# A change to a kernel

A Trainium2 kernel in Tile. Each change is traced through the code before it is run; then its result is given, and at the end why.

## The inputs

From the reference program:

~~~python
kernel_name = 'mk_gnn_resnorm_d4_gnn_r8_2c6a7d'
~~~

The reference program's inputs, by name, type and shape:

~~~text
x: float32 [12500, 32]
src: int32 [400000]
dst: int32 [400000]
edge_attr_2: float32 [400000, 2]
edge_attr_3: float32 [400000, 3]
edge_attr_5: float32 [400000, 5]
edge_weight: float32 [400000]
edge_weight1: float32 [400000, 1]
L0_gnn_W: float32 [6, 8, 8]
L1_gnn_weight: float32 [4, 4, 32, 32]
L2_gnn_g: float32 [32, 96]
L2_gnn_mu: float32 [3, 2]
L2_gnn_sigma: float32 [3, 2]
L2_gnn_root: float32 [32, 32]
L2_gnn_bias: float32 [32]
L3_gnn_w1: float32 [1, 64]
L3_gnn_b1: float32 [64]
L3_gnn_w2: float32 [64, 384]
L3_gnn_b2: float32 [384]
~~~

## The kernel

This version passes the check below. Parts that the changes do not touch are left out, as marked.

~~~python
import math
from contextlib import ExitStack, nullcontext
import concourse.bass as bass
import concourse.tile as tile
from concourse import mybir
from concourse.bass import ds
from concourse.masks import make_identity
from concourse._compat import with_exitstack
F32 = mybir.dt.float32
I32 = mybir.dt.int32
AF = mybir.ActivationFunctionType
ALU = mybir.AluOpType
AX = mybir.AxisListType
DVE = mybir.EngineType.DVE
SP = mybir.EngineType.SP
PSUM = bass.MemoryType.PSUM
DRAM = bass.MemoryType.DRAM
P = 128
F = 32
T = 5
G = 25
W = 64
U = 5
V = 16
EPS_LN = 1e-5
COMBOS = [(0, 0, 0), (0, 1, 1), (1, 0, 1), (1, 1, 0), (1, 1, 1), (2, 1, 1)]
def split(n):
    p = max(d for d in range(1, P + 1) if n % d == 0)
    return p, n // p
@with_exitstack
def kernel_body(
    ctx: ExitStack,
    tc: tile.TileContext,
    x_in: bass.AP,
# ... lines 35 to 41 left out
    w0: bass.AP,
    w1: bass.AP,
    l2_g: bass.AP,
    l2_mu: bass.AP,
    l2_sigma: bass.AP,
    l2_root: bass.AP,
    l2_bias: bass.AP,
    l3_w1: bass.AP,
# ... lines 50 to 55 left out
):
    nc = tc.nc
    N = x_in.shape[0]
    NG = src_t.shape[0]
    GT = G * T
    NS = NG * G
    SE = T * P
    PB, NB = split(N)
    PQ, RQ = split(NS)
    const = ctx.enter_context(tc.tile_pool(name="const", bufs=1))
    dram = ctx.enter_context(tc.tile_pool(name="dram", bufs=1, space=DRAM))
    ident = const.tile([P, P], F32, name="ident")
    make_identity(nc, ident)
    iota_s = const.tile([P, W], F32, name="iota_s")
# ... lines 70 to 72 left out
    psc = ctx.enter_context(tc.tile_pool(name="psc", bufs=1, space=PSUM))
    consts = psc.tile([P, W + P], F32, name="consts")
    iota_w, before_p = consts[:, 0:W], consts[:, W : W + P]
    nc.vector.tensor_copy(iota_w, iota_s)
    past = const.tile([P, 1], F32, name="past")
# ... lines 78 to 80 left out
    before = const.tile([P, P], F32, name="before")
# ... lines 82 to 92 left out
    eps_ln = const.tile([P, 1], F32, name="eps_ln")
    nc.vector.memset(eps_ln, EPS_LN)
    base_i = const.tile([1, NS], I32, name="base_i")
    src_all = const.tile([P, NG, GT], I32, name="src_all")
    rel_all = const.tile([P, NG, GT], F32, name="rel_all")
    wins_i = const.tile([1, NG], I32, name="wins_i")
    wide_i = const.tile([1, 1], I32, name="wide_i")
    nc.sync.dma_start(src_all, src_t.rearrange("n p g -> p n g"))
    with tc.tile_pool(name="pre", bufs=1) as pre:
        low_d = dram.tile([NS], F32, name="low_d")
        win_d = dram.tile([NS], I32, name="win_d")
        low = pre.tile([PQ, RQ], F32, name="low")
        low_i = pre.tile([PQ, RQ], I32, name="low_i")
        high_i = pre.tile([PQ, RQ], I32, name="high_i")
        dst_v = dst_n.rearrange("(q r e) -> q r e", r=RQ, e=SE)
        d_i = pre.tile([PQ, RQ, SE], I32, name="d_i")
# ... lines 109 to 112 left out
        span = pre.tile([PQ, RQ], I32, name="span")
        nc.vector.tensor_tensor(span, high_i, low_i, ALU.subtract)
        win = pre.tile([PQ, RQ], I32, name="win")
# ... lines 116 to 121 left out
        base_bc = pre.tile([P, NS], F32, name="base_bc")
        nc.sync.dma_start(base_bc, low_row.to_broadcast([P, NS]))
        nc.vector.tensor_copy(base_i, base_bc[0:1, :])
        dst_all = pre.tile([P, NG, GT], I32, name="dst_all")
# ... lines 126 to 132 left out
        win_row = pre.tile([1, NG, G], I32, name="win_row")
        nc.sync.dma_start(win_row, win_d.rearrange("(a n g) -> a n g", a=1, g=G))
        win_f = pre.tile([1, NG], F32, name="win_f")
        nc.vector.tensor_reduce(win_f, win_row, AX.X, ALU.max)
        nc.vector.tensor_scalar(wins_i, win_f, 1.0, None, op0=ALU.max)
        wide = pre.tile([1, 1], F32, name="wide")
        nc.vector.tensor_reduce(wide, win_f, AX.X, ALU.max)
        nc.vector.tensor_scalar(wide_i, wide, 1.0, None, op0=ALU.min)
    NT = NG * GT
    NM = N // 2
    PT, RT = split(NT)
    rel_d = dram.tile([NT * P], F32, name="rel_d")
    pair_d = dram.tile([NT], I32, name="pair_d")
    over_i = const.tile([1, 1], I32, name="over_i")
    more_i = const.tile([1, NG], I32, name="more_i")
    nid = const.tile([P, 2], F32, name="nid")
    with tc.tile_pool(name="pre1", bufs=1) as pre:
        mw_d = dram.tile([NT], F32, name="mw_d")
        t_i = pre.tile([PT, RT, P], I32, name="t_i")
        nc.sync.dma_start(t_i, dst_n.rearrange("(q r e) -> q r e", r=RT, e=P))
        pair = pre.tile([PT, RT], I32, name="pair")
        even = pre.tile([PT, RT], I32, name="even")
        top = pre.tile([PT, RT], I32, name="top")
        nc.vector.tensor_reduce(even, t_i, AX.X, ALU.min)
        nc.vector.tensor_reduce(top, t_i, AX.X, ALU.max)
        nc.vector.tensor_scalar(pair, even, 1, None, op0=ALU.logical_shift_right)
        nc.vector.tensor_scalar(even, pair, 1, None, op0=ALU.logical_shift_left)
        nc.sync.dma_start(pair_d.rearrange("(q r) -> q r", r=RT), pair)
        rel_p = pre.tile([PT, RT, P], F32, name="rel_p")
        nc.vector.tensor_tensor(
            rel_p, t_i, even[:, :, None].to_broadcast([PT, RT, P]), ALU.subtract
        )
        nc.sync.dma_start(rel_d.rearrange("(q r e) -> q r e", r=RT, e=P), rel_p)
        nc.vector.tensor_tensor(top, top, even, ALU.subtract)
        nc.vector.tensor_scalar(top, top, int(math.log2(V)), None, op0=ALU.logical_shift_right)
        mw = pre.tile([PT, RT], F32, name="mw")
        nc.vector.tensor_copy(mw, top)
        nc.sync.dma_start(mw_d.rearrange("(q r) -> q r", r=RT), mw)
        mw_row = pre.tile([1, NG, GT], F32, name="mw_row")
        nc.sync.dma_start(mw_row, mw_d.rearrange("(a n g) -> a n g", a=1, g=GT))
        more = pre.tile([1, NG], F32, name="more")
        nc.vector.tensor_reduce(more, mw_row, AX.X, ALU.max)
        over = pre.tile([1, 1], F32, name="over")
        nc.vector.tensor_reduce(over, more, AX.X, ALU.max)
        nc.vector.tensor_scalar(over_i, over, 1.0, None, op0=ALU.min)
        nc.vector.tensor_scalar(more_i, more, 1.0, None, op0=ALU.max)
        pid = pre.tile([P, 1], I32, name="pid")
        nc.gpsimd.iota(pid, pattern=[[0, 1]], base=0, channel_multiplier=1)
        nc.vector.tensor_scalar(pid, pid, 4, None, op0=ALU.logical_shift_right)
        for h in range(2):
            nc.vector.tensor_scalar(
                nid[:, h : h + 1], pid, 2.0, float(h), op0=ALU.mult, op1=ALU.add
            )
    wc0 = const.tile([P, 2, F], F32, name="wc0")
    wc1 = const.tile([F, 16, F], F32, name="wc1")
    nc.sync.dma_start(wc1, w1.rearrange("a b i o -> i (a b) o"))
    wc2 = const.tile([97, F + 1], F32, name="wc2")
    nc.vector.memset(wc2, 0.0)
    for k in range(3):
        nc.sync.dma_start(wc2[k * F : (k + 1) * F, 0:F], l2_g[:, k * F : (k + 1) * F])
    nc.vector.memset(wc2[96:97, F : F + 1], 1.0)
    root = const.tile([F, F], F32, name="root")
    nc.sync.dma_start(root, l2_root)
    bias_bc = const.tile([P, F], F32, name="bias_bc")
    nc.sync.dma_start(bias_bc, l2_bias.rearrange("(a o) -> a o", a=1).to_broadcast([P, F]))
    mu_bc = const.tile([P, 6], F32, name="mu_bc")
    nc.sync.dma_start(
        mu_bc, l2_mu.rearrange("k d -> (k d)").rearrange("(a o) -> a o", a=1).to_broadcast([P, 6])
    )
    isg_bc = const.tile([P, 6], F32, name="isg_bc")
# ... lines 203 to 206 left out
    nc.vector.tensor_tensor(isg_bc, isg_bc, isg_bc, ALU.mult)
    nc.vector.tensor_scalar(isg_bc, isg_bc, 1e-15, None, op0=ALU.add)
    nc.vector.reciprocal(isg_bc, isg_bc)
    hw = const.tile([P, 1], F32, name="hw")
    hb = const.tile([P, 1], F32, name="hb")
# ... lines 212 to 214 left out
    wr = const.tile([P, 4, 8, 16], F32, name="wr")
    b2r = const.tile([P, 4, 8, 16], F32, name="b2r")
    dists = [const.tile([P, 3, P], F32, name=f"dist{i}") for i in range(2)]
    for d in dists:
        nc.vector.memset(d, 0.0)
    wc3 = const.tile([80, F], F32, name="wc3")
    nc.vector.memset(wc3, 0.0)
    nc.sync.dma_start(wc3[0:8, 0:8], ident[0:8, 0:8])
    for f in range(3):
        nc.sync.dma_start(wc3[8 + 24 * f : 32 + 24 * f, 8:F], ident[0:24, 0:24])
    cent = const.tile([P, 4], F32, name="cent")
    for k in range(4):
        nc.vector.memset(cent[:, k : k + 1], -1.0 + 2.0 * k / 3.0)
    with (
        tc.tile_pool(name="wpre", bufs=1) as wpre,
        tc.tile_pool(name="wps", bufs=2, space=PSUM) as wps,
    ):
        rows = wpre.tile([8, 248], F32, name="rows")
        nc.sync.dma_start(rows, cg_rows)
        coef = wpre.tile([P, 2, 6, 3], F32, name="coef")
        nc.sync.dma_start(coef, cg_coef.rearrange("c p i k -> p c i k"))
        wm = wpre.tile([8, 6, 8], F32, name="wm")
        nc.sync.dma_start(wm, w0.rearrange("i m o -> m i o"))
        nc.vector.memset(wc0, 0.0)
        for c, n in ((0, 124), (1, 124)):
            pw = wps.tile([P, 6, 8], F32, name="pw")
# ... lines 241 to 247 left out
            we = wpre.tile([P, 6, 8], F32, name="we")
# ... lines 249 to 255 left out
        w2s = wpre.tile([P, 384], F32, name="w2s")
        b2s = wpre.tile([P, 384], F32, name="b2s")
# ... lines 258 to 262 left out
        ca = 0.5 / math.sqrt(math.pi)
        c0 = ca / math.sqrt(3.0)
        c1 = 1.0 / math.sqrt(8.0 * math.pi)
        c2 = 1.0 / math.sqrt(24.0 * math.pi)
        tmp = wpre.tile([P, 8, 8], F32, name="tmp")
        for w, r in ((w2s, wr), (b2s, b2r)):
# ... lines 269 to 274 left out
            nc.vector.scalar_tensor_tensor(
                r[:, 0, :, 8:16], r11[:, 0], n1 * c0, tmp, op0=ALU.mult, op1=ALU.add
            )
            nc.vector.tensor_scalar(tmp, r11[:, 2], -n1 * c2, None, op0=ALU.mult)
            for o in (1, 2):
                nc.vector.tensor_scalar(r[:, o, :, 0:8], r11[:, 1], n1 * c1, None, op0=ALU.mult)
                nc.vector.scalar_tensor_tensor(
                    r[:, o, :, 8:16], r11[:, 0], n1 * c0, tmp, op0=ALU.mult, op1=ALU.add
                )
            nc.vector.tensor_scalar(r[:, 3, :, 0:8], r00, n0 * ca, None, op0=ALU.mult)
            nc.vector.tensor_scalar(r[:, 3, :, 8:16], r01, n0 * ca, None, op0=ALU.mult)
    nodes = ctx.enter_context(tc.tile_pool(name="nodes", bufs=1))
    x_cur = nodes.tile([PB, NB, F], F32, name="x_cur")
    nc.sync.dma_start(x_cur, x_in.rearrange("(p c) f -> p c f", c=NB))
    src_c = nodes.tile([P, GT], I32, name="src_c")
    rel_c = nodes.tile([P, G, T], F32, name="rel_c")
    base_c = nodes.tile([1, G], I32, name="base_c")
    x_dram = [x_in, None] + [dram.tile([N, F], F32, name=f"x{i}") for i in (2, 3)]
    hot_d = dram.tile([NS, P, T, W], F32, name="hot_d")
    basis_d = dram.tile([NG, 16, GT, P], F32, name="basis_d")
    y_d = dram.tile([NM + 8, 16, 2 * F], F32, name="y_d")
    def edge_pass(layer, pools, acc, prepare, product, chunks, xg_psum=False):
        io, work, ps_agg, ps_x = pools
        nch = len(chunks)
        rows = chunks[0][1] - chunks[0][0]
        nc.vector.memset(acc, 0.0)
        def begin(i):
            src = io.tile([P, GT], I32, name="src")
            nc.vector.tensor_copy(src, src_all[:, ds(i, 1), :].rearrange("p a g -> p (a g)"))
            rel = io.tile([P, G, T], F32, name="rel")
            nc.vector.tensor_copy(
                rel.rearrange("p g t -> p (g t)"), rel_all[:, ds(i, 1), :].rearrange("p a g -> p (a g)")
            )
            base = io.tile([1, G], I32, name="base")
            nc.vector.tensor_copy(base, base_i[:, ds(i * G, G)])
            return src, rel, base, prepare(i)
        def gathered(s, begun):
            xg = work.tile([P, T, F], F32, name="xg", bufs=6)
            src = begun[0]
            for t in range(T):
                nc.gpsimd.indirect_dma_start(
                    out=xg[:, t, :],
                    out_offset=None,
                    in_=x_dram[layer],
                    in_offset=bass.IndirectOffsetOnAxis(
                        ap=src[:, s * T + t : s * T + t + 1], axis=0
                    ),
                )
            return xg
        def one_hot(i, s, begun, first):
            hot = work.tile([P, T, W], F32, name="hot", bufs=4)
            kept = hot_d[ds(i * G + s, 1)].rearrange("a p t w -> (a p) t w")
            if first and layer == 3:
                nc.sync.dma_start(hot, kept)
                return hot
            nc.vector.tensor_tensor(
                hot,
# ... lines 332 to 338 left out
        def aggregate(prod, hot):
            agg = ps_agg.tile([rows, nch, W], F32, name="agg")
            for c, (a, b) in enumerate(chunks):
                for t in range(T):
                    nc.tensor.matmul(
                        agg[:, c, :],
                        prod[:, t, a:b],
                        hot[:, t, :],
                        start=(t == 0),
                        stop=(t == T - 1),
                    )
            return agg
        def add_up(s, begun, agg, adds):
            with tc.issue_after(adds[-1].ins) if adds else nullcontext():
                at = nc.values_load(
                    begun[2][0:1, s : s + 1],
                    engines=[DVE],
                    min_val=0,
                    max_val=N,
                    skip_runtime_bounds_check_because="a target's index or N, by the min below",
                )
            cols = acc[:, :, ds(at, W)]
            adds.append(nc.vector.tensor_tensor(cols, cols, agg, ALU.add))
        def run(groups, first=True):
            adds = []
            for i, s, begun in groups:
                xg = gathered(s, begun)
                if xg_psum:
                    xp = ps_x.tile([P, T, F], F32, name="xp")
                    nc.scalar.copy(xp, xg)
                    xg = xp
                hot = one_hot(i, s, begun, first)
                prod = product(begun[3], i, s, xg)
                add_up(s, begun, aggregate(prod, hot), adds)
        def run_ahead(groups, first=True):
            front, radial, multiply, reduce = product
            groups = iter(groups)
            adds = []
            def begin_group(g):
                if g is None:
                    return None
                i, s, begun = g
                hot = one_hot(i, s, begun, first)
                st = front(begun[3], i, s, gathered(s, begun))
                return g, hot, st, radial(st)
# ... lines 384 to 396 left out
        def turns(j):
            begun = begin(j * U)
            for k in range(U):
                now = begun
                for s in range(G):
                    if s == G // 2 and k + 1 < U:
                        begun = begin(j * U + k + 1)
                    yield j * U + k, s, now
        with tc.For_i(0, NG // U, 1) as j:
            run(turns(j))
        wide = nc.values_load(
            wide_i[0:1, 0:1],
            min_val=0,
            max_val=1,
            skip_runtime_bounds_check_because="0 or 1, by the min above",
        )
        with tc.If(wide > 0):
            with tc.For_i(0, NG, 1) as i:
                src, rel, base, _ = begin(i)
                nc.vector.tensor_copy(rel_c, rel)
# ... lines 417 to 423 left out
                )
                with tc.For_i(0, n_win, 1):
                    nc.vector.tensor_scalar(rel_c, rel_c, float(W), None, op0=ALU.subtract)
                    nc.vector.tensor_scalar(
                        base_c, base_c, float(W), float(N), op0=ALU.add, op1=ALU.min
                    )
                    prep = prepare(i)
                    run([(i, s, (src_c, rel_c, base_c, prep)) for s in range(G)], first=False)
    def node_pass(layer, acc=None, weights=None):
        with (
            tc.tile_pool(name=f"np{layer}", bufs=1) as npool,
            tc.tile_pool(name=f"npb{layer}", bufs=2) as nbp,
            tc.tile_pool(name=f"nps{layer}", bufs=2, space=PSUM) as nps,
        ):
            rows = F + 1 if layer == 2 else F
            z = npool.tile([PB, NB, F], F32, name="z")
            if layer == 1:
                for t in range(T):
                    part = nbp.tile([PB, NB, F], F32, name="part")
                    nc.sync.dma_start(part, sums[t][0:N, :].rearrange("(p c) f -> p c f", c=NB))
                    nc.vector.tensor_tensor(z, z if t else x_cur, part, ALU.add)
            by = 10
            for b0 in range(0, 0 if layer == 1 else NB, by):
                pt = nps.tile([PB, by, rows], F32, name="pt")
                for c in range(by):
                    first = b0 + c
                    for ch, w in enumerate(weights):
                        nc.tensor.matmul(
                            pt[:, c, :],
                            acc[:, ch, first : first + (PB - 1) * NB + 1 : NB],
                            w,
                            start=(ch == 0),
                            stop=(ch == len(weights) - 1),
                        )
                zb, xb = z[:, b0 : b0 + by, :], x_cur[:, b0 : b0 + by, :]
                if layer != 2:
                    nc.vector.tensor_tensor(zb, xb, pt, ALU.add)
                    continue
                cnt = nbp.tile([PB, by, 1], F32, name="cnt")
                nc.vector.tensor_scalar(cnt, pt[:, :, F : F + 1], 1.0, None, op0=ALU.max)
                nc.vector.reciprocal(cnt, cnt)
                nc.vector.tensor_tensor(
                    zb, pt[:, :, 0:F], cnt.to_broadcast([PB, by, F]), ALU.mult
                )
                nc.vector.tensor_tensor(zb, zb, xb, ALU.add)
                nc.vector.tensor_tensor(
                    zb, zb, bias_bc[:PB, None, :].to_broadcast([PB, by, F]), ALU.add
                )
                pr = nps.tile([PB, by, F], F32, name="pr")
                for c in range(by):
                    px = nps.tile([F, PB], F32, name="px")
                    nc.tensor.transpose(px, xb[:, c, :], ident[:PB, :PB])
                    xT = nbp.tile([F, PB], F32, name="xT")
                    nc.scalar.copy(xT, px)
                    nc.tensor.matmul(pr[:, c, :], xT, root, start=True, stop=True)
                nc.vector.tensor_tensor(zb, zb, pr, ALU.add)
            m = npool.tile([PB, NB, 1], F32, name="m")
            nc.vector.tensor_reduce(m, z, AX.X, ALU.add)
            nc.vector.tensor_scalar(m, m, 1.0 / F, None, op0=ALU.mult)
            nc.vector.tensor_tensor(z, z, m.to_broadcast([PB, NB, F]), ALU.subtract)
            nc.vector.tensor_tensor(x_cur, z, z, ALU.mult)
            v = npool.tile([PB, NB, 1], F32, name="v")
            nc.vector.tensor_reduce(v, x_cur, AX.X, ALU.add)
            nc.scalar.activation(v, v, AF.Sqrt, bias=eps_ln[:PB], scale=1.0 / F)
            nc.vector.reciprocal(v, v)
            nc.vector.tensor_tensor(x_cur, z, v.to_broadcast([PB, NB, F]), ALU.mult)
            if layer:
                to = out if layer == 3 else x_dram[layer + 1]
                nc.sync.dma_start(to.rearrange("(p c) f -> p c f", c=NB), x_cur)
    def layer_pools(es, layer, agg_bufs=3, x_bufs=2):
        io = es.enter_context(tc.tile_pool(name=f"io{layer}", bufs=2))
        work = es.enter_context(tc.tile_pool(name=f"work{layer}", bufs=2))
        ps_agg = es.enter_context(tc.tile_pool(name=f"agg{layer}", bufs=agg_bufs, space=PSUM))
        ps_x = es.enter_context(tc.tile_pool(name=f"xp{layer}", bufs=x_bufs, space=PSUM)) if x_bufs else None
        return io, work, ps_agg, ps_x
    def sums_of(es, layer, rows, nch):
        pool = es.enter_context(tc.tile_pool(name=f"acc{layer}", bufs=1))
        return pool.tile([rows, nch, N + W], F32, name=f"acc{layer}")
    with ExitStack() as sums_es:
      acc0 = sums_of(sums_es, 0, 124, 2)
      with ExitStack() as es:
        pools = layer_pools(es, 0)
        io, work = pools[:2]
        ps_b = es.enter_context(tc.tile_pool(name="psb", bufs=1, space=PSUM))
        def basis_rows(i):
            u = io.tile([P, GT, 2], F32, name="u")
            nc.sync.dma_start(u, ea2_t[i])
            d = io.tile([P, GT * 2, 4], F32, name="d", bufs=1)
            nc.vector.tensor_tensor(
                d,
                u.rearrange("p e d -> p (e d)")[:, :, None].to_broadcast([P, GT * 2, 4]),
                cent[:, None, :].to_broadcast([P, GT * 2, 4]),
                ALU.subtract,
            )
            nc.scalar.activation(d, d, AF.Abs)
            nc.scalar.activation(d, d, AF.Relu, bias=1.0, scale=-1.5)
            d4 = d.rearrange("p (e d) k -> p e d k", d=2)
            basis = io.tile([P, GT * 16], F32, name="basis", bufs=1)
# ... lines 522 to 528 left out
            for b0 in range(0, GT, 32):
                pb = ps_b.tile([P, 4, P], F32, name="pb")
                bs = work.tile([P, 4, P], F32, name="bs", bufs=2)
                starts = range(b0, min(b0 + 32, GT), 8)
                nt = min(8, GT - starts[-1])
                for b, t0 in enumerate(starts):
                    n = min(8, GT - t0)
                    nc.tensor.transpose(
                        pb[: n * 16, b, :], basis[:, t0 * 16 : (t0 + n) * 16], ident
                    )
                if nt == 8:
                    nc.scalar.copy(bs[:, : len(starts)], pb[:, : len(starts)])
                else:
                    nc.scalar.copy(bs[:, : len(starts) - 1], pb[:, : len(starts) - 1])
                    nc.scalar.copy(bs[: nt * 16, len(starts) - 1], pb[: nt * 16, len(starts) - 1])
                for b, t0 in enumerate(starts):
                    n = min(8, GT - t0)
                    nc.sync.dma_start(rows_d[t0 : t0 + n], bs[: n * 16, b, :])
        def prepare0(i):
            sh = io.tile([P, GT, 9], F32, name="sh")
            nc.sync.dma_start(sh, sh_t[i])
            basis_rows(i)
            return sh
        def product0(sh, i, s, xg):
            prod = work.tile([P, T, 248], F32, name="prod")
# ... lines 554 to 565 left out
            )
            return prod
        edge_pass(0, pools, acc0, prepare0, product0, [(0, 124), (124, 248)], xg_psum=True)
      node_pass(0, acc0, [wc0[:124, 0, :], wc0[:124, 1, :]])
    sums = [dram.tile([N + P, F], F32, name=f"sums{t}") for t in range(T)]
    with ExitStack() as es:
        io = es.enter_context(tc.tile_pool(name="yio", bufs=2))
        ps_x = es.enter_context(tc.tile_pool(name="ypx", bufs=2, space=PSUM))
        ps_y = es.enter_context(tc.tile_pool(name="ypy", bufs=4, space=PSUM))
        zero = io.tile([P, NB * F], F32, name="zero", bufs=1)
        nc.vector.memset(zero, 0.0)
        for t in range(T):
            nc.sync.dma_start(sums[t][0:N, :].rearrange("(p c) f -> p (c f)", c=NB), zero[:PB])
            nc.sync.dma_start(sums[t][N : N + P, :], zero[:, 0:F])
        nc.sync.dma_start(y_d[NM : NM + 8].rearrange("m k f -> (m k) f"), zero[:, 0 : 2 * F])
        by = 4
        for b0 in range(0, NB, by):
            px = ps_x.tile([F, by, P], F32, name="px")
            for c in range(by):
                nc.tensor.transpose(px[:, c, :PB], x_cur[:, b0 + c, :], ident[:PB, :PB])
            xT = io.tile([F, by, P], F32, name="xT")
            nc.scalar.copy(xT[:, :, :PB], px[:, :, :PB])
            ys = io.tile([PB, by // 2, 16, 2, F], F32, name="ys")
            for c in range(by):
                y = ps_y.tile([PB, 16, F], F32, name="y")
                nc.tensor.matmul(
                    y.rearrange("p k o -> p (k o)"),
                    xT[:, c, :PB],
                    wc1.rearrange("i k o -> i (k o)"),
                    start=True,
                    stop=True,
                )
                copy = nc.scalar.copy if c % 2 else nc.vector.tensor_copy
                copy(ys[:, c // 2, :, c % 2, :], y)
            nc.sync.dma_start(
                y_d[0:NM].rearrange("(p q) k f -> p q (k f)", q=NB // 2)[
                    :, b0 // 2 : (b0 + by) // 2, :
                ],
                ys.rearrange("p q k h o -> p q (k h o)"),
            )
    with ExitStack() as es:
        io = es.enter_context(tc.tile_pool(name="io1", bufs=2))
        one = es.enter_context(tc.tile_pool(name="one1", bufs=1))
        work = es.enter_context(tc.tile_pool(name="work1", bufs=2))
        ps_e = es.enter_context(tc.tile_pool(name="pse", bufs=2, space=PSUM))
        ps_m = es.enter_context(tc.tile_pool(name="psm", bufs=2, space=PSUM))
        ps_s = es.enter_context(tc.tile_pool(name="pss", bufs=1, space=PSUM))
        ps_r = es.enter_context(tc.tile_pool(name="psr1", bufs=1, space=PSUM))
        def load_pairs(i, to):
            nc.sync.dma_start(to, pair_d[ds(i * GT, GT)].rearrange("(a t) -> a t", a=1))
        def turn1(i, pairs, ids):
            src_f = ps_s.tile([P, G, T], F32, name="src_f")
# ... lines 618 to 620 left out
            spare = io.tile([P, G, T], F32, name="spare")
            nc.vector.tensor_tensor(
                spare, past[:, None, :].to_broadcast([P, G, T]), src_f, ALU.subtract
            )
            for s in range(G):
                e0 = i * (G * SE) + s * SE
                def spread(of):
                    return of[ds(e0, SE)].rearrange("(a e) -> a e", a=1).to_broadcast([P, SE])
                bas = work.tile([P, T, P], F32, name="bas", bufs=3)
                nc.sync.dma_start(
# ... lines 631 to 635 left out
                rel = work.tile([P, T, P], F32, name="rel", bufs=3)
                nc.sync.dma_start(rel.rearrange("p t e -> p (t e)"), spread(rel_d))
                rel_p = ps_r.tile([P, T, P], F32, name="rel_p")
                nc.scalar.copy(rel_p, rel)
                bm = work.tile([P, 2, T, P], F32, name="bm")
                for h in range(2):
# ... lines 642 to 644 left out
                yw = work.tile([P, T, 2 * F], F32, name="yw", bufs=4)
# ... lines 646 to 656 left out
                pe = ps_e.tile([P, T, F], F32, name="pe")
# ... lines 658 to 666 left out
                msg = work.tile([P, T, F], F32, name="msg", bufs=3)
                nc.scalar.copy(msg, pe)
                row = work.tile([P, T, P], I32, name="row", bufs=3)
                nc.sync.dma_start(row.rearrange("p t e -> p (t e)"), spread(src_n))
                same = work.tile([P, T, P], F32, name="same", bufs=3)
# ... lines 672 to 674 left out
                dup = work.tile([P, T, P], F32, name="dup")
# ... lines 676 to 678 left out
                later = work.tile([P, T], F32, name="later")
                nc.vector.tensor_reduce(later, dup, AX.X, ALU.max)
                to_f = work.tile([P, T], F32, name="to_f")
                nc.vector.tensor_tensor(to_f, later, spare[:, s, :], ALU.mult)
                to = work.tile([P, T], I32, name="to", bufs=4)
                nc.vector.tensor_tensor(to, to_f, src_f[:, s, :], ALU.add)
                pm = ps_m.tile([P, T, F], F32, name="pm")
                for t in range(T):
                    nc.tensor.matmul(pm[:, t, :], same[:, t, :], msg[:, t, :], start=True, stop=True)
                add = work.tile([P, T, F], F32, name="add", bufs=4)
                nc.scalar.copy(add, pm)
                for t in range(T):
                    nc.gpsimd.indirect_dma_start(
                        out=sums[t],
                        out_offset=bass.IndirectOffsetOnAxis(ap=to[:, t : t + 1], axis=0),
                        in_=add[:, t, :],
                        in_offset=None,
                        compute_op=ALU.add,
                    )
        with tc.For_i(0, NG // U, 1) as j:
            for k in range(U):
                i = j * U + k
                pairs = io.tile([1, GT], I32, name="pairs")
                load_pairs(i, pairs)
                turn1(i, pairs, nid)
        over = nc.values_load(
            over_i[0:1, 0:1],
            min_val=0,
            max_val=1,
            skip_runtime_bounds_check_because="0 or 1, by the min above",
        )
        pairs_c = one.tile([1, GT], I32, name="pairs_c")
        nid_c = one.tile([P, 2], F32, name="nid_c")
        with tc.If(over > 0):
            with tc.For_i(0, NG, 1) as i:
                load_pairs(i, pairs_c)
                nc.vector.tensor_copy(nid_c, nid)
# ... lines 716 to 720 left out
                )
                with tc.For_i(0, n_more, 1):
                    nc.vector.tensor_scalar(
                        pairs_c, pairs_c, float(V // 2), float(NM), op0=ALU.add, op1=ALU.min
                    )
                    nc.vector.tensor_scalar(nid_c, nid_c, float(V), None, op0=ALU.add)
                    turn1(i, pairs_c, nid_c)
    node_pass(1)
    with ExitStack() as sums_es:
      acc2 = sums_of(sums_es, 2, 97, 1)
      with ExitStack() as es:
        pools = layer_pools(es, 2)
        io, work = pools[:2]
        one = es.enter_context(tc.tile_pool(name="one2", bufs=1))
        prods = [one.tile([P, T, 97], F32, name=f"prod{i}") for i in range(3)]
        for prod in prods:
            nc.vector.memset(prod[:, :, 96:97], 1.0)
        def prepare2(i):
            u = io.tile([P, GT, 2], F32, name="u")
            nc.sync.dma_start(u, ea2_t[i])
            d = io.tile([P, GT, 3, 2], F32, name="d")
            nc.vector.tensor_tensor(
                d,
                u[:, :, None, :].to_broadcast([P, GT, 3, 2]),
                mu_bc.rearrange("p (k d) -> p k d", d=2)[:, None, :, :].to_broadcast([P, GT, 3, 2]),
                ALU.subtract,
            )
            nc.vector.tensor_tensor(d, d, d, ALU.mult)
            nc.vector.tensor_tensor(
                d,
                d,
                isg_bc.rearrange("p (k d) -> p k d", d=2)[:, None, :, :].to_broadcast([P, GT, 3, 2]),
                ALU.mult,
            )
            gauss = io.tile([P, GT, 3], F32, name="gauss")
            nc.vector.tensor_reduce(gauss, d, AX.X, ALU.add)
            nc.scalar.activation(gauss, gauss, AF.Exp, scale=-0.5)
            return gauss
        def product2(gauss, i, s, xg):
            prod = prods[s % 3]
            nc.vector.tensor_tensor(
                prod[:, :, 0:96].rearrange("p t (k f) -> p t k f", f=F),
                gauss[:, s * T : (s + 1) * T, :, None].to_broadcast([P, T, 3, F]),
                xg[:, :, None, :].to_broadcast([P, T, 3, F]),
                ALU.mult,
            )
            return prod
        edge_pass(2, pools, acc2, prepare2, product2, [(0, 97)], xg_psum=True)
      node_pass(2, acc2, [wc2])
    with ExitStack() as sums_es:
      acc3 = sums_of(sums_es, 3, 80, 1)
      with ExitStack() as es:
        pools = layer_pools(es, 3, agg_bufs=1, x_bufs=0)
        io, work = pools[:2]
        ps_r = es.enter_context(tc.tile_pool(name="psr", bufs=3, space=PSUM))
        batches = [(t, min(t + 2, T)) for t in range(0, T, 2)]
        for _ in range(3):
            pr = ps_r.tile([P, 2, 512], F32, name="pr")
            for k in range(2):
                nc.tensor.matmul(
                    pr[:, k, :],
                    ident[0:64, :],
                    wr[0:64].rearrange("h o u j -> h (o u j)"),
                    start=True,
                    stop=True,
                )
        def prepare3(i):
            sh = io.tile([P, GT, 9], F32, name="sh")
            nc.sync.dma_start(sh, sh_t[i])
            rv = sh[:, :, 1:4]
            sq = io.tile([P, GT, 3], F32, name="sq", bufs=1)
            nc.vector.tensor_tensor(sq, rv, rv, ALU.mult)
            nr = io.tile([P, GT, 1], F32, name="nr", bufs=1)
            nc.vector.tensor_reduce(nr, sq, AX.X, ALU.add)
            nc.scalar.activation(nr, nr, AF.Sqrt)
            nc.vector.reciprocal(nr, nr)
            fr = io.tile([P, GT, 3, 3], F32, name="fr")
            e2, e1, q = (fr[:, :, k, :] for k in range(3))
            nc.vector.tensor_tensor(q[:, :, 0:2], rv[:, :, 1:3], nr.to_broadcast([P, GT, 2]), ALU.mult)
            nc.vector.tensor_tensor(q[:, :, 2:3], rv[:, :, 0:1], nr, ALU.mult)
            ns = io.tile([P, GT, 1], F32, name="ns", bufs=1)
            nc.vector.tensor_scalar(ns, q[:, :, 2:3], 0.0, -2.0, op0=ALU.is_ge, op1=ALU.mult)
            nc.vector.tensor_scalar(ns, ns, 1.0, None, op0=ALU.add)
            g = io.tile([P, GT, 1], F32, name="g", bufs=1)
            nc.vector.tensor_tensor(g, q[:, :, 2:3], ns, ALU.subtract)
            nc.vector.reciprocal(g, g)
            m = io.tile([P, GT, 3], F32, name="m", bufs=1)
            nc.vector.tensor_tensor(m[:, :, 0:2], q[:, :, 0:2], g.to_broadcast([P, GT, 2]), ALU.mult)
# ... lines 809 to 821 left out
        def front3(fr, i, s, xg):
# ... lines 823 to 830 left out
            h = work.tile([P, 3, P], F32, name="h", bufs=3)
# ... lines 832 to 834 left out
            tv = work.tile([P, T, 3, 8, 3], F32, name="tv")
# ... lines 836 to 839 left out
            fa = work.tile([P, T, 4, 16], F32, name="fa", bufs=3)
# ... lines 841 to 850 left out
        def radial3(st):
            h = st[0]
            prs = []
            for a, b in batches:
                pr = ps_r.tile([P, 2, 512], F32, name="pr")
# ... lines 856 to 870 left out
        def multiply3(st, prs):
            fa = st[2].rearrange("p t o j -> p (t o) j")
            big = work.tile([P, T * 4, 8, 16], F32, name="big")
            for (a, b), pr in zip(batches, prs):
                nc.vector.tensor_tensor(
                    big[:, a * 4 : b * 4],
                    pr[:, : b - a, :].rearrange("p t (o u j) -> p (t o) u j", u=8, j=16),
                    fa[:, a * 4 : b * 4, None, :].to_broadcast([P, (b - a) * 4, 8, 16]),
                    ALU.mult,
                )
            return big
        def reduce3(st, big):
            frs = st[1]
            msg = work.tile([P, T, 104], F32, name="msg", bufs=3)
# ... lines 885 to 917 left out
    def qmat(l):
        q = np.zeros((2 * l + 1, 2 * l + 1), dtype=np.complex128)
        for m in range(-l, 0):
            q[l + m, l + abs(m)] = 1 / np.sqrt(2)
            q[l + m, l - abs(m)] = -1j / np.sqrt(2)
        q[l, l] = 1.0
        for m in range(1, l + 1):
            q[l + m, l + abs(m)] = (-1) ** m / np.sqrt(2)
            q[l + m, l - abs(m)] = 1j * (-1) ** m / np.sqrt(2)
        return (-1j) ** l * q
# ... lines 928 to 936 left out
    rows = np.zeros((8, 248), np.float32)
# ... lines 938 to 942 left out
        rows[m, r] = 1.0
# ... lines 944 to 947 left out
def kernel(**inputs):
# ... lines 949 to 954 left out
    def by_tile(v):
        v = v.reshape(turns, G * T, P, *v.shape[1:])
        return np.ascontiguousarray(np.swapaxes(v, 1, 2))
    rows, coef = _layer0_tables()
# ... lines 959 to 985 left out
    args = [
        nc.dram_tensor(k, v.shape, mybir.dt.from_np(v.dtype), kind="ExternalInput").ap()
        for k, v in arrays.items()
    ]
    args.append(nc.dram_tensor("out_0", (n_nodes, F), F32, kind="ExternalOutput").ap())
# ... lines 991 to 995 left out
~~~

## The check

Each version is built for the chip and then run in the instruction-level simulator with its race detector on. The run must end, and the outputs must be finite and agree with the reference within bounds. A version can fail by a data race, a semaphore race, a deadlock, NaN or inf, wrong values, a read of memory that it has not written, or a refusal by the build. The simulator fills memory that was never written with NaN and refuses most reads of bytes that still belong to an earlier tile. Tile gives a tile its slot at its first write; tiles of one tag take their slots in the order in which the code first writes them, while other ready work may be reordered; a deadlock over slots is found when the kernel is built.

## Change 1, to the kernel above

~~~diff
--- before.py
+++ after.py
@@ -21,6 +21,8 @@
 G = 25
 W = 64
 U = 5
+Q = 4
+BN = 16
 V = 16
 EPS_LN = 1e-5
 COMBOS = [(0, 0, 0), (0, 1, 1), (1, 0, 1), (1, 1, 0), (1, 1, 1), (2, 1, 1)]
@@ -184,15 +186,15 @@
                 nid[:, h : h + 1], pid, 2.0, float(h), op0=ALU.mult, op1=ALU.add
             )
     wc0 = const.tile([P, 2, F], F32, name="wc0")
-    wc1 = const.tile([F, 16, F], F32, name="wc1")
-    nc.sync.dma_start(wc1, w1.rearrange("a b i o -> i (a b) o"))
-    wc2 = const.tile([97, F + 1], F32, name="wc2")
-    nc.vector.memset(wc2, 0.0)
+    wc1 = const.tile([Q * F, 16, F], F32, name="wc1")
+    root = const.tile([Q * F, Q * F], F32, name="root")
+    nc.vector.memset(root, 0.0)
+    for c in range(Q):
+        nc.scalar.dma_start(wc1[c * F : (c + 1) * F], w1.rearrange("a b i o -> i (a b) o"))
+        nc.scalar.dma_start(root[c * F : (c + 1) * F, c * F : (c + 1) * F], l2_root)
+    wc2 = const.tile([96, F], F32, name="wc2")
     for k in range(3):
-        nc.sync.dma_start(wc2[k * F : (k + 1) * F, 0:F], l2_g[:, k * F : (k + 1) * F])
-    nc.vector.memset(wc2[96:97, F : F + 1], 1.0)
-    root = const.tile([F, F], F32, name="root")
-    nc.sync.dma_start(root, l2_root)
+        nc.sync.dma_start(wc2[k * F : (k + 1) * F, :], l2_g[:, k * F : (k + 1) * F])
     bias_bc = const.tile([P, F], F32, name="bias_bc")
     nc.sync.dma_start(bias_bc, l2_bias.rearrange("(a o) -> a o", a=1).to_broadcast([P, F]))
     mu_bc = const.tile([P, 6], F32, name="mu_bc")
@@ -293,6 +295,18 @@
     hot_d = dram.tile([NS, P, T, W], F32, name="hot_d")
     basis_d = dram.tile([NG, 16, GT, P], F32, name="basis_d")
     y_d = dram.tile([NM + 8, 16, 2 * F], F32, name="y_d")
+    sums = [dram.tile([N + P, F], F32, name=f"sums{t}") for t in range(T)]
+    zero = nodes.tile([P, Q * F], F32, name="zero")
+    nc.vector.memset(zero, 0.0)
+    for t in range(T):
+        nc.scalar.dma_start(
+            sums[t][0:N, :].rearrange("(p r c) f -> p r (c f)", p=PB, c=Q),
+            zero[:PB, None, :].to_broadcast([PB, NB // Q, Q * F]),
+        )
+        nc.scalar.dma_start(sums[t][N : N + P, :], zero[:, 0:F])
+    nc.scalar.dma_start(
+        y_d[NM : NM + 8].rearrange("m (r k) f -> (m r) (k f)", k=2), zero[: 8 * 8, :]
+    )
     def edge_pass(layer, pools, acc, prepare, product, chunks, xg_psum=False):
         io, work, ps_agg, ps_x = pools
         nch = len(chunks)
@@ -429,67 +443,82 @@
                     )
                     prep = prepare(i)
                     run([(i, s, (src_c, rel_c, base_c, prep)) for s in range(G)], first=False)
-    def node_pass(layer, acc=None, weights=None):
+    def by_rows(ps, sb, cols, name):
+        px = ps.tile([Q * F, P], F32, name=f"px_{name}")
+        nc.tensor.transpose(
+            px[:, :PB], cols.rearrange("p c f -> p (c f)"), ident[:PB, :PB]
+        )
+        xT = sb.tile([Q * F, P], F32, name=f"xT_{name}")
+        nc.scalar.copy(xT[:, :PB], px[:, :PB])
+        return xT
+    def node_pass(layer, acc=None, weights=None, own=None, more=None, bufs=2):
         with (
             tc.tile_pool(name=f"np{layer}", bufs=1) as npool,
-            tc.tile_pool(name=f"npb{layer}", bufs=2) as nbp,
+            tc.tile_pool(name=f"npb{layer}", bufs=bufs) as nbp,
             tc.tile_pool(name=f"nps{layer}", bufs=2, space=PSUM) as nps,
+            tc.tile_pool(name=f"npz{layer}", bufs=1, space=PSUM) as npz,
         ):
-            rows = F + 1 if layer == 2 else F
-            z = npool.tile([PB, NB, F], F32, name="z")
-            if layer == 1:
-                for t in range(T):
-                    part = nbp.tile([PB, NB, F], F32, name="part")
-                    nc.sync.dma_start(part, sums[t][0:N, :].rearrange("(p c) f -> p c f", c=NB))
-                    nc.vector.tensor_tensor(z, z if t else x_cur, part, ALU.add)
-            by = 10
-            for b0 in range(0, 0 if layer == 1 else NB, by):
-                pt = nps.tile([PB, by, rows], F32, name="pt")
-                for c in range(by):
-                    first = b0 + c
-                    for ch, w in enumerate(weights):
-                        nc.tensor.matmul(
-                            pt[:, c, :],
-                            acc[:, ch, first : first + (PB - 1) * NB + 1 : NB],
-                            w,
-                            start=(ch == 0),
-                            stop=(ch == len(weights) - 1),
+            if layer == 2:
+                cnt = npool.tile([PB, NB, 1], F32, name="cnt")
+                nc.sync.dma_start(
+                    cnt.rearrange("p c a -> p (c a)"),
+                    acc[96:97, 0, 0:N].rearrange("a (p c) -> a p c", c=NB),
+                )
+                nc.vector.tensor_scalar(cnt, cnt, 1.0, None, op0=ALU.max)
+                nc.vector.reciprocal(cnt, cnt)
+            for b0 in range(0, NB, BN):
+                b1 = min(b0 + BN, NB)
+                n = b1 - b0
+                xb = x_cur[:, b0:b1, :]
+                z = nbp.tile([PB, BN, F], F32, name="z")[:, :n, :]
+                if layer == 1:
+                    for t in range(T):
+                        part = nbp.tile([PB, BN, F], F32, name="part", bufs=2 * T)[:, :n, :]
+                        queue = nc.scalar if t % 2 else nc.sync
+                        queue.dma_start(
+                            part, sums[t][0:N, :].rearrange("(p c) f -> p c f", c=NB)[:, b0:b1, :]
                         )
-                zb, xb = z[:, b0 : b0 + by, :], x_cur[:, b0 : b0 + by, :]
-                if layer != 2:
-                    nc.vector.tensor_tensor(zb, xb, pt, ALU.add)
-                    continue
-                cnt = nbp.tile([PB, by, 1], F32, name="cnt")
-                nc.vector.tensor_scalar(cnt, pt[:, :, F : F + 1], 1.0, None, op0=ALU.max)
-                nc.vector.reciprocal(cnt, cnt)
-                nc.vector.tensor_tensor(
-                    zb, pt[:, :, 0:F], cnt.to_broadcast([PB, by, F]), ALU.mult
-                )
-                nc.vector.tensor_tensor(zb, zb, xb, ALU.add)
-                nc.vector.tensor_tensor(
-                    zb, zb, bias_bc[:PB, None, :].to_broadcast([PB, by, F]), ALU.add
-                )
-                pr = nps.tile([PB, by, F], F32, name="pr")
-                for c in range(by):
-                    px = nps.tile([F, PB], F32, name="px")
-                    nc.tensor.transpose(px, xb[:, c, :], ident[:PB, :PB])
-                    xT = nbp.tile([F, PB], F32, name="xT")
-                    nc.scalar.copy(xT, px)
-                    nc.tensor.matmul(pr[:, c, :], xT, root, start=True, stop=True)
-                nc.vector.tensor_tensor(zb, zb, pr, ALU.add)
-            m = npool.tile([PB, NB, 1], F32, name="m")
-            nc.vector.tensor_reduce(m, z, AX.X, ALU.add)
-            nc.vector.tensor_scalar(m, m, 1.0 / F, None, op0=ALU.mult)
-            nc.vector.tensor_tensor(z, z, m.to_broadcast([PB, NB, F]), ALU.subtract)
-            nc.vector.tensor_tensor(x_cur, z, z, ALU.mult)
-            v = npool.tile([PB, NB, 1], F32, name="v")
-            nc.vector.tensor_reduce(v, x_cur, AX.X, ALU.add)
-            nc.scalar.activation(v, v, AF.Sqrt, bias=eps_ln[:PB], scale=1.0 / F)
-            nc.vector.reciprocal(v, v)
-            nc.vector.tensor_tensor(x_cur, z, v.to_broadcast([PB, NB, F]), ALU.mult)
-            if layer:
-                to = out if layer == 3 else x_dram[layer + 1]
-                nc.sync.dma_start(to.rearrange("(p c) f -> p c f", c=NB), x_cur)
+                        nc.vector.tensor_tensor(z, z if t else xb, part, ALU.add)
+                else:
+                    pz = npz.tile([PB, BN // Q, P], F32, name="pz")
+                    for q in range(n // Q):
+                        ps = nps.tile([P, P], F32, name="ps")
+                        for ch, w in enumerate(weights):
+                            for c in range(Q):
+                                at = b0 + q * Q + c
+                                nc.tensor.matmul(
+                                    ps[c * F : (c + 1) * F, :PB],
+                                    w,
+                                    acc[: w.shape[0], ch, at : at + (PB - 1) * NB + 1 : NB],
+                                    start=(ch == 0),
+                                    stop=(ch == len(weights) - 1),
+                                )
+                        sT = nbp.tile([P, P], F32, name="sT")
+                        nc.scalar.copy(sT[:, :PB], ps[:, :PB])
+                        nc.tensor.transpose(pz[:, q, :], sT[:, :PB], ident)
+                    pz = pz[:, : n // Q, :].rearrange("p q (c f) -> p (q c) f", f=F)
+                    if layer == 2:
+                        nc.vector.tensor_tensor(
+                            z, pz, cnt[:, b0:b1, :].to_broadcast([PB, n, F]), ALU.mult
+                        )
+                        nc.vector.tensor_tensor(z, z, own[:, b0:b1, :], ALU.add)
+                    else:
+                        nc.vector.tensor_tensor(z, xb, pz, ALU.add)
+                m = nbp.tile([PB, BN, 1], F32, name="m")[:, :n, :]
+                nc.vector.tensor_reduce(m, z, AX.X, ALU.add)
+                nc.vector.tensor_scalar(m, m, 1.0 / F, None, op0=ALU.mult)
+                nc.vector.tensor_tensor(z, z, m.to_broadcast([PB, n, F]), ALU.subtract)
+                nc.vector.tensor_tensor(xb, z, z, ALU.mult)
+                v = nbp.tile([PB, BN, 1], F32, name="v")[:, :n, :]
+                nc.vector.tensor_reduce(v, xb, AX.X, ALU.add)
+                nc.scalar.activation(v, v, AF.Sqrt, bias=eps_ln[:PB], scale=1.0 / F)
+                nc.vector.reciprocal(v, v)
+                nc.vector.tensor_tensor(xb, z, v.to_broadcast([PB, n, F]), ALU.mult)
+                if layer:
+                    to = out if layer == 3 else x_dram[layer + 1]
+                    nc.sync.dma_start(to.rearrange("(p c) f -> p c f", c=NB)[:, b0:b1, :], xb)
+                if more:
+                    more(b0, b1)
     def layer_pools(es, layer, agg_bufs=3, x_bufs=2):
         io = es.enter_context(tc.tile_pool(name=f"io{layer}", bufs=2))
         work = es.enter_context(tc.tile_pool(name=f"work{layer}", bufs=2))
@@ -566,43 +595,34 @@
             )
             return prod
         edge_pass(0, pools, acc0, prepare0, product0, [(0, 124), (124, 248)], xg_psum=True)
-      node_pass(0, acc0, [wc0[:124, 0, :], wc0[:124, 1, :]])
-    sums = [dram.tile([N + P, F], F32, name=f"sums{t}") for t in range(T)]
-    with ExitStack() as es:
-        io = es.enter_context(tc.tile_pool(name="yio", bufs=2))
-        ps_x = es.enter_context(tc.tile_pool(name="ypx", bufs=2, space=PSUM))
-        ps_y = es.enter_context(tc.tile_pool(name="ypy", bufs=4, space=PSUM))
-        zero = io.tile([P, NB * F], F32, name="zero", bufs=1)
-        nc.vector.memset(zero, 0.0)
-        for t in range(T):
-            nc.sync.dma_start(sums[t][0:N, :].rearrange("(p c) f -> p (c f)", c=NB), zero[:PB])
-            nc.sync.dma_start(sums[t][N : N + P, :], zero[:, 0:F])
-        nc.sync.dma_start(y_d[NM : NM + 8].rearrange("m k f -> (m k) f"), zero[:, 0 : 2 * F])
-        by = 4
-        for b0 in range(0, NB, by):
-            px = ps_x.tile([F, by, P], F32, name="px")
-            for c in range(by):
-                nc.tensor.transpose(px[:, c, :PB], x_cur[:, b0 + c, :], ident[:PB, :PB])
-            xT = io.tile([F, by, P], F32, name="xT")
-            nc.scalar.copy(xT[:, :, :PB], px[:, :, :PB])
-            ys = io.tile([PB, by // 2, 16, 2, F], F32, name="ys")
-            for c in range(by):
-                y = ps_y.tile([PB, 16, F], F32, name="y")
-                nc.tensor.matmul(
-                    y.rearrange("p k o -> p (k o)"),
-                    xT[:, c, :PB],
-                    wc1.rearrange("i k o -> i (k o)"),
-                    start=True,
-                    stop=True,
-                )
-                copy = nc.scalar.copy if c % 2 else nc.vector.tensor_copy
-                copy(ys[:, c // 2, :, c % 2, :], y)
-            nc.sync.dma_start(
-                y_d[0:NM].rearrange("(p q) k f -> p q (k f)", q=NB // 2)[
-                    :, b0 // 2 : (b0 + by) // 2, :
-                ],
-                ys.rearrange("p q k h o -> p q (k h o)"),
-            )
+      with (
+          tc.tile_pool(name="yio", bufs=4) as yio,
+          tc.tile_pool(name="ypx", bufs=1, space=PSUM) as ypx,
+          tc.tile_pool(name="ypy", bufs=3, space=PSUM) as ypy,
+      ):
+          def table(b0, b1):
+              for c0 in range(b0, b1, Q):
+                  xT = by_rows(ypx, yio, x_cur[:, c0 : c0 + Q, :], "y")
+                  ys = yio.tile([PB, Q // 2, 16, 2, F], F32, name="ys")
+                  for c in range(Q):
+                      y = ypy.tile([PB, 16, F], F32, name="y")
+                      nc.tensor.matmul(
+                          y.rearrange("p k o -> p (k o)"),
+                          xT[c * F : (c + 1) * F, :PB],
+                          wc1[c * F : (c + 1) * F].rearrange("i k o -> i (k o)"),
+                          start=True,
+                          stop=True,
+                      )
+                      copy = nc.scalar.copy if c % 2 else nc.vector.tensor_copy
+                      copy(ys[:, c // 2, :, c % 2, :], y)
+                  queue = nc.scalar if c0 % (2 * Q) else nc.sync
+                  queue.dma_start(
+                      y_d[0:NM].rearrange("(p q) k f -> p q (k f)", q=NB // 2)[
+                          :, c0 // 2 : (c0 + Q) // 2, :
+                      ],
+                      ys.rearrange("p q k h o -> p q (k h o)"),
+                  )
+          node_pass(0, acc0, [wc0[:124, 0, :], wc0[:124, 1, :]], more=table)
     with ExitStack() as es:
         io = es.enter_context(tc.tile_pool(name="io1", bufs=2))
         one = es.enter_context(tc.tile_pool(name="one1", bufs=1))
@@ -728,6 +748,7 @@
     node_pass(1)
     with ExitStack() as sums_es:
       acc2 = sums_of(sums_es, 2, 97, 1)
+      own = sums_es.enter_context(tc.tile_pool(name="own", bufs=1)).tile([PB, NB, F], F32, name="own")
       with ExitStack() as es:
         pools = layer_pools(es, 2)
         io, work = pools[:2]
@@ -735,6 +756,18 @@
         prods = [one.tile([P, T, 97], F32, name=f"prod{i}") for i in range(3)]
         for prod in prods:
             nc.vector.memset(prod[:, :, 96:97], 1.0)
+        with tc.tile_pool(name="ownp", bufs=1, space=PSUM) as ownp:
+            for c0 in range(0, NB, Q):
+                xT = by_rows(ownp, io, x_cur[:, c0 : c0 + Q, :], "own")
+                pr = ownp.tile([PB, Q, F], F32, name="pr")
+                nc.tensor.matmul(
+                    pr.rearrange("p c f -> p (c f)"), xT[:, :PB], root, start=True, stop=True
+                )
+                to = own[:, c0 : c0 + Q, :]
+                nc.vector.tensor_tensor(to, x_cur[:, c0 : c0 + Q, :], pr, ALU.add)
+                nc.vector.tensor_tensor(
+                    to, to, bias_bc[:PB, None, :].to_broadcast([PB, Q, F]), ALU.add
+                )
         def prepare2(i):
             u = io.tile([P, GT, 2], F32, name="u")
             nc.sync.dma_start(u, ea2_t[i])
@@ -766,7 +799,7 @@
             )
             return prod
         edge_pass(2, pools, acc2, prepare2, product2, [(0, 97)], xg_psum=True)
-      node_pass(2, acc2, [wc2])
+      node_pass(2, acc2, [wc2], own=own)
     with ExitStack() as sums_es:
       acc3 = sums_of(sums_es, 3, 80, 1)
       with ExitStack() as es:
~~~

### Trace

1. Hunks in order.
- Constants `Q = 4`, `BN = 16`.
- `wc1` becomes [128, 16, 32], four copies; `root` becomes a [128, 128] block diagonal over a memset; `wc2` shrinks to [96, 32].
- `sums`, a [128, 128] `zero` and the zeroing DMAs move ahead of layer 0, onto the scalar queue.
- New `by_rows`; `node_pass` runs in blocks of 16 columns, with PSUM pools `nps` (tag `ps`, 2 bufs) and `npz` (`pz`, 1 buf); `cnt` comes by DMA from `acc[96:97]`.
- The y table becomes `table`, called per block in `node_pass(0)`; pools `yio`, `ypx`, `ypy`.
- New tile `own`, filled through PSUM pool `ownp`, passed to `node_pass(2)`.

2. Shapes. N is `x_in.shape[0]`, split into PB and NB. The old loops step NB by 10 and by 4 with unclamped slices, so NB is a multiple of 20 and `NB // Q` is exact. The old `pt` for layer 2 is 10 × 33 × 4 = 1320 bytes, one bank. With NB = 80 all blocks have n = 16; with NB = 20 the last has n = 4, still a multiple of Q.

3. Constants. `root`: memset, then four DMAs into [0:32, 0:32] up to [96:128, 96:128]; overlapping writes to one tile, which Tile tracks and orders. `wc1`: four DMAs cover all 128 partitions, the last dimension `o` contiguous. `wc2`: three DMAs cover 0:96 × 0:32, so the removed memset leaves nothing unwritten.

4. Zeroing. `sums[t][0:N]` as `(p r c) f`, p = PB, c = 4, gives r = NB/4 and 128 elements per run; the source repeats `zero` with step 0. The Trainium skill, DMA: Bandwidth & Descriptors, allows a repeating source and forbids only a repeating destination; each destination row appears once. `y_d[NM:NM+8]` is [8, 16, 64]; with k = 2, r = 8, it becomes [64, 128], matching `zero[:64, :]`. `zero` lives in `nodes`, so no slot is freed under these reads. The later scatter-adds into `sums[t]` use the same DRAM tile objects, so the write-then-accumulate dependency stays tracked, with the layer 0 loop between them.

5. Aggregate matmuls. `ps[c*F:(c+1)*F, :PB] = w.T @ acc[...]`: lhsT `w` is [K, 32] with K = 124, 96, 80; rhs [K, PB]. Outputs start at partitions 0, 32, 64, 96, all legal column tile positions. For layer 2, `acc[:96]` drops the count row, matching `wc2`. The last column read is NB−1 + (PB−1)·NB = N−1, inside N + W.

6. Do interleaved groups in one bank clear each other? Layer 0 order: ch 0 with c = 0..3 `start=True`, then ch 1 with c = 0..3 accumulating. The Trainium skill, PSUM — Partial Sum Buffer, states that a first matmul clears bits only in the quadrants it writes. With M = 32 each c owns one quadrant, so c = 1's start leaves quadrant 0's bits set and ch 1 adds. All four share one row position, differing only in column tile, which that page permits in one bank. The sums come out right.

7. Back-transpose. `sT[:, :PB]` is copied from `ps[:, :PB]`, every quadrant written. Its transpose is [PB, 128] into `pz[:, q, :]`; `pz` is 4 × 128 × 4 = 2048 bytes, one bank, and nothing accumulates there. Element (q, c·32+f) is column b0+4q+c, which `(q c) f` reproduces. `pz[:, :n//Q]` reads only written parts. Each VectorE add or multiply has at most one PSUM input.

8. `cnt`. Source is partition 96 of `acc2`, [1, PB, NB], steps NB and 1 within the partition; destination [PB, NB]. Node p·NB+c lands at `cnt[p, c]`, equal to the old `pt[:, c, F]`. The partition comes from dimension 0 only and no later step crosses a row. Element counts agree at N. The two patterns differ in rank, and the Trainium skill does not say how the builder pairs them; a small doubt remains.

9. In-place `xb`. Block b0 reads `xb` into `z`, overwrites it with squares, then with the result; blocks touch disjoint columns. In layer 2, `own` = x + x·root + bias is computed from `x_cur` after `node_pass(1)` and before `node_pass(2)` rewrites it, so z = mean + own equals the old sum. `xT` row (c f) against block-diagonal `root` gives column (c o). `own` covers all NB columns.

10. `table`. `by_rows` transposes [PB, 128] contiguous columns to [128, PB]. Matmul c reads `xT` and `wc1` at partitions 32c..32c+32, K = 32, so these are four different row tiles. Do two share a bank? Each `y` is its own tile, 16 × 32 × 4 = 2048 bytes. With 3 bufs, c = 3 takes a slot only after the copy of that slot's earlier `y`, which follows that matmul's completion. Live tiles hold separate banks, so no row-tile collision arises. The `y_d` slices c0/2..c0/2+2 are disjoint across both queues.

11. PSUM in `node_pass(0)`: `consts` (192 × 4 = 768 bytes) 1 bank, `ypx` 1, `ypy` 3, `nps` 2, `npz` 1: 8 of 8. `layer_pools` and `psb` are closed by then. It fits exactly. Other layers: 1 + 2 + 1 = 4.

12. PSUM at `ownp`: `consts` 1; `agg2` 3 bufs of 64 × 4 = 256 bytes, 3 banks; `xp2` 2 bufs of 640 bytes, 2 banks; `ownp` tags `px_own` and `pr`, 512 bytes each, 2 banks. Total 8, again exactly full and no more.

13. SBUF. During `node_pass(0)` `acc0` stays live, 8·(N+64) bytes per partition, and `yio` adds 4 × (8192 + 512) = 34816 bytes; `ys` is 2 × 16 × 2 × 32 × 4 = 8192. Against that, the full `z` is gone, and the closed edge pools held `prod` (2 × 4960), `basis` (8000), `d` (4000), `sh` (2 × 4500), `hot` (4 × 1280), `xg` (6 × 640), `bs` (2 × 2048): about 44 KB, more than `yio` plus roughly 6 KB in `nbp`. Layer 2 gains `own`, NB × 128 bytes, while `acc2` is half of `acc0`. Neither place exceeds the layer 0 edge pass, which itself grows by about 1 KB from `root` and `zero`.

14. Slots. `part` has 10 bufs for 5 per block; `z`, `m`, `v`, `sT` are released within their block; `pz` is freed by the `z` operation before the next block's first transpose. `px_y` is freed by its copy. No tile waits on a later tile of its own tag. The layer 3 call to `node_pass` is among the lines left out and is unchanged by the diff; `weights` stays the third parameter.

15. Weighing. No certain fault was found. The remaining risks are build-side: the rank-mismatched `cnt` DMA, matmul tile positions at partition 96, and two exactly full PSUM budgets. The riskiest new access is the interleaved accumulation into `ps`, closed by `ps[c * F : (c + 1) * F, :PB]`, one quadrant per group. The version is expected to pass.

Verdict before the run: it passes the check (chance of passing: 66 in 100).

### Result

The version passed the check. It also gave the right result on a Trainium2 chip.

## Why change 1 passed

A near version failed with a data race:

~~~text
PsumBankConflict: PSUM bank conflict (core 0): PE WRITE(pr_19573) and the earlier PE WRITE(pr_19573) both use PSUM bank 7, partitions 0-31, and nothing orders them: the earlier instruction is PE instruction #16379 and engine PE is only synchronized with PE instructions through #16378. PSUM collision: two Tensor Engine matmuls from different row tiles (stationary operands at SBUF partitions 0 and 32, tiling mode 32x128) write the same PSUM bank quadrant (partitions 0-124 and 0-124) without ordering. The PE array runs different row tiles of one tiling mode concurrently; on trn2 this is NRT error 1004 (PSUM_COLLISION) at 4 or more fp32 columns per matmul and silently wrong sums at 1-2 columns.
[cut]
~~~

From that version to this one:

~~~diff
--- before.py
+++ after.py
@@ -188,8 +188,9 @@
     wc0 = const.tile([P, 2, F], F32, name="wc0")
     wc1 = const.tile([Q * F, 16, F], F32, name="wc1")
-    root = const.tile([Q * F, F], F32, name="root")
+    root = const.tile([Q * F, Q * F], F32, name="root")
+    nc.vector.memset(root, 0.0)
     for c in range(Q):
         nc.scalar.dma_start(wc1[c * F : (c + 1) * F], w1.rearrange("a b i o -> i (a b) o"))
-        nc.scalar.dma_start(root[c * F : (c + 1) * F], l2_root)
+        nc.scalar.dma_start(root[c * F : (c + 1) * F, c * F : (c + 1) * F], l2_root)
     wc2 = const.tile([96, F], F32, name="wc2")
     for k in range(3):
@@ -760,12 +761,7 @@
                 xT = by_rows(ownp, io, x_cur[:, c0 : c0 + Q, :], "own")
                 pr = ownp.tile([PB, Q, F], F32, name="pr")
-                for c in range(Q):
-                    nc.tensor.matmul(
-                        pr[:, c, :],
-                        xT[c * F : (c + 1) * F, :PB],
-                        root[c * F : (c + 1) * F],
-                        start=True,
-                        stop=True,
-                    )
+                nc.tensor.matmul(
+                    pr.rearrange("p c f -> p (c f)"), xT[:, :PB], root, start=True, stop=True
+                )
                 to = own[:, c0 : c0 + Q, :]
                 nc.vector.tensor_tensor(to, x_cur[:, c0 : c0 + Q, :], pr, ALU.add)
~~~

The most exposed place is the new `own` block. `by_rows` puts four node columns on four 32-partition groups of `xT`. The near version ran one matmul per group, `xT[c * F : (c + 1) * F, :PB]` against `root[c * F : (c + 1) * F]`, each writing `pr[:, c, :]`. `pr` is 4 × 32 × 4 = 512 bytes, one tile in one bank, so four row tiles wrote one bank on the same partitions. The message reports exactly that: two writes to `pr_19573`, stationary operands at partitions 0 and 32, bank 7, #16379 not ordered before the later write.

The rule comes from the message and from the Trainium skill, PSUM — Partial Sum Buffer: different row tiles must not write one bank at once; different column tiles may.

This version widens `root` to `[Q * F, Q * F]`, zeroes it with `nc.vector.memset(root, 0.0)`, places `l2_root` on the diagonal, and issues the single matmul `pr.rearrange("p c f -> p (c f)"), xT[:, :PB], root`: one 128-row operand, one write per `pr`.

The row-sliced matmuls survive in `table`, protected by `y = ypy.tile([PB, 16, F], F32, name="y")` inside the `c` loop: each row tile gets a 2048-byte tile, a bank of its own.

The trace in hindsight. One count is off: step 11's 4 banks for the other layers does not hold for layer 1, whose branch allocates neither `ps` nor `pz`; the error is on the safe side. Step 10 applied the deciding rule, but only at one place: it tested the row-tile collision in `table` and closed it on separate `y` banks; step 6 closed the column-tile groups in `ps`. Step 9 checked the block-diagonal `root` for values only and did not note that the single matmul is what keeps row tiles out of `pr`, the near version's fault. Step 15 named `ps` as the riskiest access, while the near version failed at `pr`. Step 14 rested on the left-out layer 3 call. The result settles the doubts of steps 8 and 15: the `cnt` DMA, tile positions at partition 96 and both 8-of-8 PSUM budgets build and give right values, on the chip too.

To carry over. When a change stacks several small operands on 32-partition groups and slices the stationary operand by group, check which PSUM bank each matmul writes: different row tiles of one tiling mode must not write the same PSUM bank quadrant without ordering, so give each row tile a bank of its own, or merge the groups into one matmul against a zeroed block-diagonal weight.
